# A change to a kernel

A Trainium2 kernel in raw Bass. Each change is traced through the code before it is run; then its result is given, and at the end why.

## The inputs

The reference program's inputs, by name, type and shape:

~~~text
L0_attn_x: float32 [8, 1024, 256]
L0_attn_phase: float32 [4, 256]
L0_attn_Wq: float32 [256, 1024]
L0_attn_bq: float32 [1024]
L0_attn_Wk: float32 [256, 1024]
L0_attn_bk: float32 [1024]
L0_attn_Wv: float32 [256, 1024]
L0_attn_bv: float32 [1024]
L0_attn_Wo: float32 [1024, 256]
L0_attn_bo: float32 [256]
L0_ffn_router_w: float32 [8, 256]
L0_ffn_router_b: float32 [8]
L0_ffn_temperature: float32 [1]
L0_ffn_wg: float32 [8, 256, 512]
L0_ffn_wp: float32 [8, 256, 512]
L0_ffn_wo: float32 [8, 512, 256]
~~~

## The kernel

This version passes the check below. Parts that the changes do not touch are left out, as marked.

~~~python
from contextlib import ExitStack
import concourse.bass as bass
from concourse import mybir
F32 = mybir.dt.float32
F32R = mybir.dt.float32r
I32 = mybir.dt.int32
ALU = mybir.AluOpType
ACT = mybir.ActivationFunctionType
AX = mybir.AxisListType
NB, S, D, H = 8, 1024, 256, 4
E, F = 8, 512
N = NB * S
NT = N // 128
# ... lines 14 to 18 left out
class Chain:
    def __init__(self, eng, sem):
        self.eng, self.sem, self.n = eng, sem, 0
    def __call__(self, ins):
        self.n += 1
        ins.then_inc(self.sem, 1)
        self.eng.wait_ge(self.sem, self.n)
def program(nc, x, phase, Wq, bq, Wk, bk, Wv, bv, Wo, bo, rw, rb, temp, wg, wp, wo, out):
    ctx = ExitStack()
    def sb(name, shape, dt=F32):
        return ctx.enter_context(nc.sbuf_tensor(name, shape, dt))
    def sem(name):
        return ctx.enter_context(nc.semaphore(name))
    with ctx:
# ... lines 33 to 40 left out
        WM = sb("WM", [128, 24576])
        X = WM[:, 0:NT * D].rearrange("p (n d) -> p n d", d=D)
# ... lines 43 to 45 left out
        AUX = sb("AUX", [128, 8192])
        Wv_s = WM[:, 16384:18432].rearrange("p (k n) -> p k n", k=2)
        Wst = [[WM[:, 20480 + 1024 * (2 * w + k):21504 + 1024 * (2 * w + k)] for k in range(2)] for w in range(2)]
        big = [AUX[:, 512 * i:512 * i + 512] for i in range(12)]
# ... lines 50 to 54 left out
        QT = WM[:, 0:16384].rearrange("p (x c n) -> p x c n", x=4, c=2)
        XB = sb("XB", [128, 4, D])
        XH = sb("XH", [128, 2, 512], F32R)
        XL = sb("XL", [128, 2, 512], F32R)
        XTJ = sb("XTJ", [128, 2, 4, 128])
        UN = sb("UN", [128, 3, 512])
        US = sb("US", [128, 3, 4, D])
        TM = sb("TM", [128, 512])
        AB = sb("AB", [128, 2, 512])
        AT = sb("AT", [128, 2, 128])
# ... lines 65 to 68 left out
        XG = AUX[:, 0:512].rearrange("p (a d) -> p a d", a=2)
        XGT = AUX[:, 512:1024].rearrange("p (a k n) -> p a k n", a=2, k=2)
        GR = AUX[:, 1024:1536]
        HS = AUX[:, 1536:2560].rearrange("p (a f) -> p a f", a=2)
        HT = AB[:, :, :].rearrange("p a (c n) -> p a c n", c=4)
# ... lines 74 to 83 left out
        ident = sb("ident", [128, 128])
# ... lines 85 to 90 left out
        pht = sb("pht", [128, 8])
        php = sb("php", [128, 4, 8])
        trig = sb("trig", [128, 2, 8])
        bqk = sb("bqk", [128, 2, 8])
        bcs = sb("bcs", [128, 2, 2, 8])
        rstd = sb("rstd", [128, NT])
        slot_m, slot_p, mark, gate = (big[11][:, 128 * i:128 * i + 128].rearrange("p (k n) -> p k n", k=2)
                                      for i in range(4))
        WvT = US[:, 0:2, :, :].rearrange("p a c d -> p (a c) d")
        Wo_s = XB[:, :, :], XTJ[:, :, :, :].rearrange("p k (a j) r -> p (k a) (j r)", a=2)
        c4 = US[0:4, 2, :, :].rearrange("p c d -> p (c d)")
        bvT = AT[:, 0, 0:8]
        eoff = sb("eoff", [128, NW], I32)
        iom_i = eoff
        iom = big[10][:, 0:NM]
        iom_f = big[10][:, 136:136 + NW]
        ior_f = big[10][:, 272:400]
        ior_i = UN[:, 0, 0:128].bitcast(I32)
        eh = sb("eh", [128, H, H])
# ... lines 110 to 116 stand in the diff
        i8 = sb("i8", [128, 2, E], I32)
        SS = sb("SS", [128, 2, 16])
        SE = sb("SE", [128, 2, 16])
        SA = sb("SA", [128, 4, 16])
        sx = sb("sx", [128, 3, 4])
        nmr = UN[:, 0, 192:192 + NT]
        mean = UN[:, 1, 0:NT]
# ... lines 124 to 129 stand in the diff
            q, c = divmod(g, 24)
            if c < 16:
                return ((0, 1, 2, 4, 5) if q <= QE else (0, 1, 2, 6, 7))[c % 5]
            return (c - 15) % 3
        held, prior = {}, {}
        for g in range(24 * NQ):
            prior[g] = held.get(bank(g))
            held[bank(g)] = g
# ... lines 138 to 143 stand in the diff
        s_const = sem("s_const")
        s_io = sem("s_io")
        s_pc = sem("s_pc")
        s_vc, s_ac = sem("s_vc"), sem("s_ac")
        s_sinv, s_sina, s_trig = sem("s_sinv"), sem("s_sina"), sem("s_trig")
# ... lines 149 to 156 stand in the diff
        s_wgl, s_wol = sem("s_wgl"), sem("s_wol")
        s_xb, s_xt, s_xtc, s_xtd = sem("s_xb"), sem("s_xt"), sem("s_xtc"), sem("s_xtd")
        s_ch, s_ca, s_cd = sem("s_ch"), sem("s_ca"), sem("s_cd")
        s_s, s_sm1, s_sub, s_exp, s_atc, s_mx, s_ro = (
            sem(n) for n in ("s_s", "s_sm1", "s_sub", "s_exp", "s_atc", "s_mx", "s_ro"))
        s_uw = [sem(f"s_uw{i}") for i in range(3)]
        s_us = [sem(f"s_us{i}") for i in range(3)]
        s_rs = [sem("s_rs0"), sem("s_rs1")]
        s_g = [sem("s_g0"), sem("s_g1")]
        s_gt, s_gtc, s_u, s_gr, s_h, s_ht, s_htc, s_dn, s_ye = (
            sem(n) for n in ("s_gt", "s_gtc", "s_u", "s_gr", "s_h", "s_ht", "s_htc", "s_dn", "s_ye"))
        s_y = [sem("s_y0"), sem("s_y1")]
        s_cl, s_ct, s_cg = (sem(n) for n in ("s_cl", "s_ct", "s_cg"))
        s_e1, s_et, s_eg, s_e2, s_eo, s_es = (sem(n) for n in ("s_e1", "s_et", "s_eg", "s_e2", "s_eo", "s_es"))
        s_wsp, s_md, s_xtj, s_gi = (sem(n) for n in ("s_wsp", "s_md", "s_xtj", "s_gi"))
        s_ml = [sem(f"s_ml{j}") for j in range(4)]
        s_o = sem("s_o")
        s_sa2, s_pm = sem("s_sa2"), sem("s_pm")
# ... lines 175 to 205 left out
        def _(e):
# ... lines 207 to 210 left out
            for j in range(2):
                e.dma_start(Wo_s[j], Wo[512 * j:512 * j + 512, :].rearrange("(c p) n -> p c n", p=128)).then_inc(s_wo, 16)
# ... lines 213 to 219 left out
            e.wait_ge(s_mc, 18)
            for j in range(4):
                e.dma_start(brow_d[8 * j:8 * j + 8, :].rearrange("(g a) n -> g (a n)", g=4),
                            c4[:, 256 * j:256 * j + 256]).then_inc(s_c4d, 16)
            def load_xb(q):
                e.wait_ge(s_x[q], 48)
                e.wait_ge(s_xt, 2 * q)
# ... lines 227 to 289 left out
            def segment(q0, q1):
# ... lines 291 to 322 left out
                else:
                    e.wait_ge(s_ch, 24 * NQ)
# ... lines 325 to 338 left out
            store_c(NQ - 1)
            e.wait_ge(s_o, 64 * (NQ - QE))
            e.wait_ge(s_es, 64 * QE)
# ... lines 342 to 347 stand in the diff
            ch(e.memset(ones[:, :], 1.0))
            e.affine_select(out=upper, in_=ones[:, :], compare_op=ALU.is_gt, fill=0.0,
                            base=0, pattern=[[1, 128]], channel_multiplier=-1).then_inc(s_const, 1)
            e.memset(eps[:, :], 1e-5).then_inc(s_const, 1)
            e.iota(iom_i[:, :], [[1, NW]], base=0, channel_multiplier=0)
            e.iota(ioe_i[:, :], [[-1, E]], base=E, channel_multiplier=0)
# ... lines 354 to 361 left out
            e.drain().then_inc(s_io, 1)
            def xtj(q):
# ... lines 364 to 369 stand in the diff
                            XTJ[:, k, 2 * j:2 * j + 2, :],
                            XH[:, k, :].bitcast(F32).rearrange("p (r j) -> p j r", j=4)[:, 2 * j:2 * j + 2, :],
                            XL[:, k, :].bitcast(F32).rearrange("p (r j) -> p j r", j=4)[:, 2 * j:2 * j + 2, :], ALU.add)
                    ins.then_inc(s_xtj, 1)
            def marks(n):
                for k in range(2):
# ... lines 376 to 380 left out
                    e.tensor_scalar(rank1h[:, j % 16, :], ior_f, slot_p[:, k, n:n + 1], mark[:, k, n:n + 1],
                                    ALU.is_equal, ALU.mult).then_inc(s_oa, 1)
# ... lines 383 to 385 left out
            for n in range(NT):
# ... lines 387 to 406 left out
            def total(q):
# ... lines 408 to 413 left out
                for i in range(4):
                    for k, y in enumerate((y1, y2)):
                        ins = e.tensor_tensor(y[:, i, :], y[:, i, :], GP[:, i, k, q, None].broadcast_to([128, D]),
                                              ALU.mult)
                ch(ins)
                for i in range(4):
                    ins = e.tensor_tensor(y1[:, i, :], y1[:, i, :], y2[:, i, :], ALU.add)
                ch(ins)
                for i in range(4):
                    ins = e.tensor_tensor(y1[:, i, :], y1[:, i, :], xn[:, i, :], ALU.add)
                ins.then_inc(s_et if q < QE else s_ct, 1)
            def result(n):
# ... lines 426 to 429 left out
                ch(e.tensor_tensor(r, r, y2[:, i, :], ALU.mult))
# ... lines 431 to 443 left out
                    finish(q - 1)
        @block.scalar
# ... lines 446 to 463 stand in the diff
                e.activation(v, v, ACT.Sqrt, bias=eps[:, 0:1]).then_inc(s_sd, 1)
            def routed(i):
                e.wait_ge(s_rt, i + 1)
                if i >= 2:
                    e.wait_ge(s_rm, i - 1)
                e.activation(RT[:, i % 2, 0:512], (bT, bH)[i % 2][:, :], ACT.Copy).then_inc(s_rtc, 1)
            e.wait_ge(s_const, 3)
            deviation(0)
            for i in range(NT // 2):
                g = i // 4
                if i % 4 == 0:
                    e.wait_ge(s_ln, g + 1)
                elif i % 4 == 2 and g < 7:
                    deviation(g + 1)
# ... lines 478 to 490 stand in the diff
                o, i, f = ((ex, t, ACT.Exp), (sm[2], sm[1], ACT.Ln),
                           (ex, t, ACT.Exp), (sm[2], bP[:, 128:192], ACT.Ln))[k]
                if k == 3:
                    e.wait_ge(s_sp, 3 * it + 3)
                else:
                    e.wait_ge(s_sv, 6 * it + (1, 2, 5)[k])
                e.activation(o, i, f).then_inc(s_sa, 1)
# ... lines 498 to 507 stand in the diff
                    k, g, jp = j // 8, j // 2 % 4, j % 2
# ... lines 509 to 518 stand in the diff
                if q < QE:
                    e.wait_ge(s_et, q + 1)
                    e.activation(cE2, cE1, ACT.Silu).then_inc(s_eg, 1)
                else:
# ... lines 523 to 538 stand in the diff
                    for c in range(24):
                        e.wait_ge(s_ch, 24 * q + c + 1)
                        b = ps[bank(24 * q + c)][:, :]
                        if c < 16:
                            x, i = c // 8, c % 8
                            e.activation(QT[:, 2 * x, i % 2, :].rearrange("p (t h) -> p t h", h=H)[:, :, i // 2], b,
                                         ACT.Identity, bias=bcs[:, x, 0, i:i + 1],
                                         scale=trig[:, 0, i:i + 1]).then_inc(s_ca, 1)
                        else:
# ... lines 548 to 550 left out
                            e.activation(UN[:, w % 3, :], b, ACT.Copy).then_inc(s_ca, 1)
                        if 24 * q + c in side:
                            side[24 * q + c]()
                        if q > QE and c == 18:
                            silu(q - 1)
                        if q + 1 < q1 and c in (17, 20):
                            xt(q + 1, c // 20)
# ... lines 558 to 565 left out
            e.wait_ge(s_trig, 1)
            segment(0, QE)
            def gt(m):
# ... lines 569 to 571 left out
                e.activation(XGT[:, m % 2, :, :].rearrange("p k n -> p (k n)"), mX[:, 0:256],
                             ACT.Copy).then_inc(s_gtc, 1)
# ... lines 574 to 578 left out
            def ht(m):
# ... lines 580 to 582 left out
                e.activation(HT[:, m % 2, :, :].rearrange("p c n -> p (c n)"), mH[:, :], ACT.Copy).then_inc(s_htc, 1)
            def ye(m):
# ... lines 585 to 587 left out
                e.activation(YS[:, m % 2, :], mY[m % 2][:, 0:256], ACT.Copy).then_inc(s_ye, 1)
            gt(0)
            for m in range(NM + 2):
# ... lines 591 to 596 left out
                if m >= NM:
                    xt(QE, m - NM)
                if m >= 2:
                    ye(m - 2)
            segment(QE, NQ)
# ... lines 602 to 608 stand in the diff
                    if i >= 3:
                        e.wait_ge(s_wvtc, i - 2)
                    for c in range(2):
                        for k in range(2):
                            col = 128 * (2 * i + c)
# ... lines 614 to 627 stand in the diff
                        mm = e.transpose((bT, bH)[i % 2][:, 256 * k + 128 * n:256 * k + 128 * n + 128],
# ... lines 629 to 648 stand in the diff
                e.wait_ge(s_sv, 6 * it + (3, 4, 6)[k])
                if k == 0:
                    mm = e.transpose(bP[0:64, 0:128], sm[3], ident[:, :])
                elif k == 1:
                    mm = e.matmul(bP[:, 256:320], ones[0:64, :], sm[5][0:64, :], start=True, stop=True)
                else:
                    mm = e.matmul(bP[:, 128:192], ones[:, :], sm[6], start=True, stop=True)
                mm.then_inc(s_sp, 1)
            def sink_end():
# ... lines 658 to 685 stand in the diff
                    e.wait_ge(s_xb, 32 * q)
                if n:
                    e.wait_ge(s_xtd, n)
                src = XB if q else X
# ... lines 690 to 695 stand in the diff
                    e.wait_ge(s_ca, o + 1)
                    e.wait_ge(s_cd, 16 * (o // 24) + min(o % 24 + 1, 16))
# ... lines 698 to 701 left out
                return ps[bank(n)]
            def scores(n):
                if n >= 2:
                    e.wait_ge(s_sm1, n - 1)
                for c in range(4):
                    col = 128 * (4 * (n % 4) + c)
                    for x in range(2):
                        for h in range(2):
                            mm = e.matmul(pS[n % 2][:, 128 * c:128 * c + 128], QT[:, x, h, col:col + 128],
                                          QT[:, 2 + x, h, col:col + 128], start=(x == h == 0), stop=(x == h == 1))
                mm.then_inc(s_s, 1)
            def mix(n):
# ... lines 714 to 719 left out
                for c in range(4):
                    mm = e.matmul(pM(n)[32 * c:32 * c + 32, :],
                                  AT[:, n % 2, 32 * c:32 * c + 32], US[:, n % 3, c, :], start=True, stop=True)
                mm.then_inc(s_mx, 1)
            def place(js):
                for j in js:
                    e.wait_ge(s_oa, 3 * (j // 4) + min(j % 4, 2) + 1)
                    e.wait_ge(s_ob, 2 * (j // 4) + (2 if j % 4 == 3 else 1))
                    e.matmul(pD[:, 0:NW], rank1h[:, j % 16, :], tile1h[:, j % 16, :],
                             start=(j == 0), stop=(j == 2 * NT - 1)).then_inc(s_od, 1)
            def weigh():
                e.wait_ge(s_sel, 1)
                gv = gate.rearrange("p k (b h z) -> p k b h z", b=NB, h=H)
                for i in range(4):
                    for h in range(H):
                        mm = e.matmul(pD[:, 32 * i:32 * i + 32], seli[:, h, i, :], gv[:, :, :, h, :],
# ... lines 736 to 744 stand in the diff
                    for c in range(24):
                        b = ring(24 * q + c)
                        if c < 16:
                            for k in range(2):
                                for w, xx in ((WH, XH), (WH, XL), (WL, XH)):
                                    mm = e.matmul(b[:, :], w[:, k, 128 * c:128 * c + 128], xx[:, k, :],
                                                  start=(k == 0 and w is WH and xx is XH), stop=(k == 1 and w is WL))
                        else:
                            if c == 16:
                                e.wait_ge(s_xtj, 2 * q + 2)
# ... lines 755 to 759 left out
                            for k in range(2):
                                mm = e.matmul(b[:, :], XTJ[:, k, a // 2, :], M_s[:, k, 512 * a:512 * a + 512],
                                              start=(k == 0), stop=(k == 1))
                        mm.then_inc(s_ch, 1)
                        if 24 * q + c in side:
                            side[24 * q + c]()
                        place(lists.get((q, c), ()))
                        if q > q0 and c in (18, 20, 22, 23):
# ... lines 768 to 783 left out
            e.wait_ge(s_mc, 18)
            segment(0, QE)
            off = {}
            def gt(m):
# ... lines 788 to 790 left out
                for k in range(2):
                    mm = e.transpose(mX[:, 128 * k:128 * k + 128], XG[:, m % 2, 128 * k:128 * k + 128], ident[:, :])
                mm.then_inc(s_gt, 1)
            regs = [e.alloc_register(f"eo{i}") for i in range(4)]
            def up(m):
# ... lines 796 to 800 left out
                for b, base in ((mG[m % 2], 0), (mP[m % 2], 16384)):
                    for k in range(2):
                        mm = e.matmul(b[:, :], XGT[:, m % 2, k, :], WM[:, bass.ds(off[m] + (base + 512 * k), 512)],
                                      start=(k == 0), stop=(k == 1))
                mm.then_inc(s_u, 1)
            def ht(m):
# ... lines 807 to 809 left out
                for c in range(4):
                    mm = e.transpose(mH[:, 128 * c:128 * c + 128], HS[:, m % 2, 128 * c:128 * c + 128], ident[:, :])
                mm.then_inc(s_ht, 1)
            def down(m):
                if m == 0:
                    e.wait_ge(s_wol, 16 * E)
# ... lines 816 to 818 left out
                for c in range(4):
                    mm = e.matmul(mY[m % 2][:, 0:256], HT[:, m % 2, c, :],
                                  WM[:, bass.ds(off[m] + (8192 + 256 * c), 256)], start=(c == 0), stop=(c == 3))
                mm.then_inc(s_dn, 1)
            e.wait_ge(s_wgl, 32 * E)
# ... lines 824 to 828 left out
            for m in range(NM + 2):
# ... lines 830 to 835 left out
                if m >= NM:
                    xt(QE, m - NM)
# ... lines 838 to 842 left out
        def _(e):
            ch = Chain(e, s_vc)
            TWO_PI_HI, TWO_PI_LO = 6.28125, 0.0019353071795864769
# ... lines 846 to 865 stand in the diff
            ch(e.tensor_reduce(mask8[:, :], maskt[:, :].rearrange("p (a t) -> p t a", t=8), AX.X, ALU.add))
            def stats(q):
                e.wait_ge(s_x[q], 16)
                for i in range(4):
                    ins = e.bn_stats(st[:, 4 * q + i, :], X[:, 4 * q + i, :])
                return ins
            def moments(g):
# ... lines 873 to 876 left out
                e.tensor_scalar(mean[:, o], mean[:, o], 0.5, None, ALU.mult)
                ch(e.scalar_tensor_tensor(rstd[:, o], rstd[:, o], 0.25, rstd[:, o], ALU.mult, ALU.mult))
                e.scalar_tensor_tensor(tA[:, o], tA[:, o], 1.0 / D, rstd[:, o], ALU.mult, ALU.add).then_inc(s_var, 1)
            def scales(g):
                o = slice(8 * g, 8 * g + 8)
                e.wait_ge(s_sd, g + 1)
# ... lines 883 to 892 stand in the diff
                e.wait_ge(s_qk, 64)
# ... lines 894 to 899 stand in the diff
            def bie(a):
                return a.rearrange("p (b i e) -> p b i e", b=NB, i=8)
            def over_e(a):
                return a[:, :, None].broadcast_to([128, NT, E])
            def over_n(a):
                return a[:, None, :].broadcast_to([128, NT, E])
            def over_i(a):
                return a.rearrange("p (b e) -> p b e", e=E)[:, :, None, :].broadcast_to([128, NB, 8, E])
            side = {}
            e.wait_ge(s_io, 1)
            ch(e.tensor_copy(iom[:, :], iom_i[:, 0:NM]))
            ch(e.tensor_copy(ioe[:, :], ioe_i))
# ... lines 912 to 933 stand in the diff
                    e.tensor_tensor(ne(t), ne(sc), over_e(m64), ALU.subtract).then_inc(s_sv, 1)
                elif k == 1:
                    e.wait_ge(s_sa, 4 * it + 1)
                    e.tensor_reduce(s64, ne(ex), AX.X, ALU.add).then_inc(s_sv, 1)
                elif k == 2:
                    e.wait_ge(s_sa, 4 * it + 2)
                    ch(e.tensor_tensor(ne(sc), ne(t), over_e(l64), ALU.subtract))
                    e.tensor_reduce(cm, sc.rearrange("p (b i e) -> p b e i", b=NB, i=8), AX.X,
                                    ALU.max).then_inc(s_sv, 1)
                elif k == 3:
                    e.wait_ge(s_sp, 3 * it + 1)
                    ch(e.tensor_reduce(cmx[0:64, 0:1], bP[0:64, 0:128], AX.X, ALU.max))
                    e.tensor_scalar(dg[0:64, :], ident[0:64, 0:64], cmx[0:64, 0:1], None, ALU.mult).then_inc(s_sv, 1)
                elif k == 4:
                    e.wait_ge(s_sp, 3 * it + 2)
                    e.tensor_tensor(bie(t), bie(sc), over_i(bP[:, 256:320]), ALU.subtract).then_inc(s_sv, 1)
                elif k == 5:
                    e.wait_ge(s_sa, 4 * it + 3)
                    e.tensor_reduce(cs, ex.rearrange("p (b i e) -> p b e i", b=NB, i=8), AX.X,
                                    ALU.add).then_inc(s_sv, 1)
                else:
                    e.wait_ge(s_sa, 4 * it + 4)
                    ins = e.tensor_tensor(bie(sc), bie(t), over_i(l64), ALU.subtract)
                    if it + 1 < ITERS:
                        ch(ins)
# ... lines 959 to 965 stand in the diff
                ch(e.tensor_reduce(v, ne(g), AX.X, ALU.max))
                ch(e.tensor_tensor(ne(t), ne(g), over_e(v), ALU.is_equal))
                ch(e.tensor_tensor(ne(t), ne(t), over_n(ioe[:, :]), ALU.mult))
                ch(e.tensor_reduce(f, ne(t), AX.X, ALU.max))
                ch(e.tensor_tensor(ne(oh), over_n(ioe[:, :]), over_e(f), ALU.is_equal))
            def gates():
                e.wait_ge(s_sa, 4 * ITERS + 1)
                ch(e.tensor_reduce(s64, ne(ex), AX.X, ALU.add))
                ch(e.tensor_scalar(s64, s64, 1e-8, None, ALU.add))
                ch(e.reciprocal(m64, s64))
                ch(e.tensor_tensor(ne(ex), ne(ex), over_e(m64), ALU.mult))
            def top1():
                top(ex, v1, f1, oh1)
                ch(e.scalar_tensor_tensor(sc, oh1, -4.0, ex, ALU.mult, ALU.add))
            def top2():
                top(sc, v2, f1, oh2)
# ... lines 982 to 984 left out
                ch(e.reciprocal(rec, den))
                e.tensor_tensor(gate[:, 0, :], v1, rec, ALU.mult)
                e.tensor_tensor(gate[:, 1, :], v2, rec, ALU.mult)
            def ranks():
# ... lines 989 to 999 left out
                ch(e.tensor_tensor_scan(tend, one[:, 0:8], ntf, 0.0, ALU.mult, ALU.add))
                ch(e.tensor_tensor(tst, tend, ntf, ALU.subtract))
                ch(e.scalar_tensor_tensor(off, tst, 128.0, e8, ALU.mult, ALU.subtract))
                ch(e.tensor_tensor(ne(pos), ne(bG[:, :]), t.rearrange("p (e n) -> p n e", e=E), ALU.add))
                ch(e.tensor_tensor(ne(pos), ne(pos), over_n(off), ALU.add))
            def slotted(k, oh):
                p = sm[13].bitcast(I32)
                ch(e.tensor_tensor(t, oh, pos, ALU.mult))
                ch(e.tensor_reduce(m64, ne(t), AX.X, ALU.add))
# ... lines 1009 to 1013 left out
                ins = e.tensor_copy(slot_p[:, k, :], lo)
                if k == 0:
                    ch(ins)
                else:
                    ins.then_inc(s_disp, 1)
            def experts():
                tend = sm[12][:, 16:24]
                em3 = em.rearrange("p (m e) -> p m e", e=7)
                ch(e.tensor_tensor(em3, iom[:, :, None].broadcast_to([128, NM, 7]),
# ... lines 1023 to 1050 stand in the diff
            def soft_a(n):
                e.wait_ge(s_s, n + 1)
                e.tensor_tensor(TM[:, :].rearrange("p (c t g) -> p c t g", c=4, g=H),
                                pS[n % 2][:, :].rearrange("p (c t g) -> p c t g", c=4, g=H), diag,
                                ALU.mult).then_inc(s_sm1, 1)
                e.wait_ge(s_sm1, n + 1)
                ch(e.tensor_reduce(g4(SS, n), TM[:, :].rearrange("p (c t g) -> p c g t", c=4, g=H), AX.X, ALU.add))
                ch(e.tensor_reduce(sx[:, 0, :], g4(SS, n), AX.X, ALU.max))
                e.tensor_tensor(g4(SS, n), g4(SS, n), sx[:, 0, :, None].broadcast_to([128, 4, 4]),
                                ALU.subtract).then_inc(s_sub, 1)
            def soft_b(n):
                e.wait_ge(s_exp, n + 1)
                ch(e.tensor_reduce(sx[:, 1, :], g4(SE, n), AX.X, ALU.add))
                ch(e.reciprocal(sx[:, 2, :], sx[:, 1, :]))
                e.tensor_tensor(SA[:, n % 4, :].rearrange("p (c g) -> p c g", g=H), g4(SE, n),
                                sx[:, 2, :, None].broadcast_to([128, 4, 4]), ALU.mult).then_inc(s_sa2, 1)
            def spread(n):
                e.wait_ge(s_sa2, n + 1)
                ch(e.tensor_tensor(AC[:, 0, :].rearrange("p (c t g) -> p c t g", c=4, g=H),
                                   SA[:, n % 4, :].rearrange("p (c g) -> p c g", g=H)[:, :, None, :]
                                   .broadcast_to([128, 4, 8, H]),
                                   mask8[:, None, :, None].broadcast_to([128, 4, 8, H]), ALU.mult))
# ... lines 1073 to 1077 left out
                e.tensor_tensor(AT[:, n % 2, :].rearrange("p (c r h) -> p c r h", c=4, h=H),
# ... lines 1079 to 1081 left out
                                ALU.mult).then_inc(s_atc, 1)
            def biased(n):
# ... lines 1084 to 1087 left out
                e.tensor_tensor(u, u, BR[:, None, :].broadcast_to([128, 4, D]), ALU.add).then_inc(s_ub, 1)
# ... lines 1089 to 1099 left out
            def marks(gs):
                e.wait_ge(s_disp, 1)
                for g in gs:
                        if g >= 4:
                            e.wait_ge(s_od, 4 * g - 12)
                        e.tensor_tensor(tile1h[:, 4 * (g % 4):4 * (g % 4) + 4, :].rearrange("p (n k) m -> p n k m", k=2),
                                        iom_f[:, None, None, :].broadcast_to([128, 2, 2, NW]),
                                        slot_m[:, :, 2 * g:2 * g + 2].rearrange("p k n -> p n k")[:, :, :, None]
                                        .broadcast_to([128, 2, 2, NW]), ALU.is_equal).then_inc(s_ob, 1)
                        e.tensor_scalar(rank1h[:, (4 * g + 3) % 16, :], ior_f, slot_p[:, 1, 2 * g + 1:2 * g + 2],
                                        mark[:, 1, 2 * g + 1:2 * g + 2], ALU.is_equal, ALU.mult).then_inc(s_ob, 1)
            def listed():
                e.wait_ge(s_od, 2 * NT)
# ... lines 1113 to 1117 left out
                e.tensor_tensor(none, none, dum, ALU.mult)
# ... lines 1119 to 1126 left out
                for h in range(H):
                    ins = e.tensor_tensor(seli[:, h, :, :].rearrange("p i (r a) -> p (i r) a", a=H),
                                          ident[:, :, None].broadcast_to([128, 128, H]),
# ... lines 1130 to 1138 stand in the diff
                    for c in range(24):
                        if c < 16:
                            e.wait_ge(s_ca, 24 * q + c + 1)
                            x, i = c // 8, c % 8
                            e.tensor_scalar(QT[:, 2 * x + 1, i % 2, :].rearrange("p (t h) -> p t h", h=H)[:, :, i // 2],
                                            ps[bank(24 * q + c)][:, :], bqk[:, x, i:i + 1], trig[:, 1, i:i + 1],
                                            ALU.add, ALU.mult).then_inc(s_cd, 1)
                        if 24 * q + c in side:
                            side[24 * q + c]()
                        if q > q0:
# ... lines 1149 to 1158 left out
                        if q + 1 < q1 and c in (17, 20):
                            xt(q + 1, c // 20)
# ... lines 1161 to 1183 left out
            for m in range(NM):
# ... lines 1185 to 1187 left out
                e.tensor_tensor(HS[:, m % 2, :], GR[:, :], mP[m % 2][:, :], ALU.mult).then_inc(s_h, 1)
# ... lines 1189 to 1207 left out
~~~

## The check

Each version is built for the chip and then run in the instruction-level simulator with its race detector on. The run must end, and the outputs must be finite and agree with the reference within bounds. A version can fail by a data race, a semaphore race, a deadlock, NaN or inf, wrong values, a read of memory that it has not written, or a refusal by the build. The simulator fills memory that was never written with NaN and refuses most reads of bytes that still belong to an earlier tile.

## Change 1, to the kernel above

~~~diff
--- before.py
+++ after.py
@@ -110,7 +110,7 @@
         GP = sb("GP", [128, 4, 2, NQ])
         ioe_i = UN[:, 0, 128:136].bitcast(I32)
         ioe = sb("ioe", [128, E])
-        rwT = sb("rwT", [128, 2, E])
+        rwT = big[0][:, 0:64].rearrange("p (k e) -> p k e", k=2)
         rb_b = sb("rb_b", [128, E])
         tmp_b = sb("tmp_b", [128, 2])
         eps = sb("eps", [128, 1])
@@ -124,6 +124,7 @@
         tA = UN[:, 1, 64:64 + NT]
         st = UN[:, 1, 128:128 + 6 * NT].rearrange("p (n s) -> p n s", s=6)
         RT = AB
+        RS = TM[:, :].rearrange("p (a n) -> p a n", a=2)
         ps = [ctx.enter_context(nc.psum_tensor(f"ps{i}", [128, 512], F32)) for i in range(8)]
         pXT, pS, pD = ps[3], ps[4:6], ps[7]
         def bank(g):
@@ -138,6 +139,7 @@
         def pM(n):
             return ps[6][:, 256 * (n % 2):256 * (n % 2) + 256] if n < 4 * QE else ps[6 + n % 2][:, 0:256]
         bT, bH, bP, bG = ps[4:8]
+        mb = ps[0], ps[1], ps[2], ps[4], ps[5]
         mG, mP, mX, mH, mY = ps[0:2], ps[2:4], ps[4], ps[5], ps[6:8]
         s_wv, s_wo, s_qk, s_ph, s_sm = (sem(n) for n in ("s_wv", "s_wo", "s_qk", "s_ph", "s_sm"))
         s_x = [sem(f"s_x{i}") for i in range(NQ)]
@@ -149,8 +151,8 @@
         s_c4d, s_b3, s_ub = (sem(n) for n in ("s_c4d", "s_b3", "s_ub"))
         s_wvt, s_wvtc, s_m, s_mc = sem("s_wvt"), sem("s_wvtc"), sem("s_m"), sem("s_mc")
         s_var, s_sd, s_xn = sem("s_var"), sem("s_sd"), sem("s_xn")
-        s_ln, s_rm = sem("s_ln"), sem("s_rm")
-        s_rt, s_rtc, s_rtd = sem("s_rt"), sem("s_rtc"), sem("s_rtd")
+        s_ln, s_rm, s_re, s_r = sem("s_ln"), sem("s_rm"), sem("s_re"), sem("s_r")
+        s_rt, s_rtc, s_sc, s_rw0, s_rwl = (sem(n) for n in ("s_rt", "s_rtc", "s_sc", "s_rw0", "s_rwl"))
         s_sv, s_sa, s_sp = sem("s_sv"), sem("s_sa"), sem("s_sp")
         s_disp, s_eoff = sem("s_disp"), sem("s_eoff")
         s_dum, s_oa, s_ob, s_od, s_sel, s_gp = (sem(n) for n in ("s_dum", "s_oa", "s_ob", "s_od", "s_sel", "s_gp"))
@@ -342,6 +344,7 @@
         @block.gpsimd
         def _(e):
             ch = Chain(e, s_pc)
+            e.memset(big[0][:, 0:64], 0.0).then_inc(s_rw0, 1)
             ch(e.memset(ident[:, :], 0.0))
             e.affine_select(out=ident[:, :], in_=ident[:, :], compare_op=ALU.not_equal, fill=1.0,
                             base=0, pattern=[[-1, 128]], channel_multiplier=1).then_inc(s_const, 1)
@@ -364,6 +367,8 @@
                 e.wait_ge(s_xtd, 2 * q + 2)
                 if q:
                     e.wait_ge(s_ch, 24 * q)
+                else:
+                    e.wait_ge(s_m, 18)
                 for k in range(2):
                     for j in range(2):
                         ins = e.tensor_tensor(
@@ -446,18 +451,16 @@
         def _(e):
             ch = Chain(e, s_ac)
             with nc.allow_non_contiguous_dma(reason="small transposed vectors"):
+                e.wait_ge(s_rw0, 1)
+                for k in range(2):
+                    e.dma_start(rwT[:, k, 0:E], rw[:, 128 * k:128 * k + 128].rearrange("e p -> p e")).then_inc(s_rwl, 16)
                 e.dma_start(pht[:, :], phase.rearrange("h (c p) -> p (h c)", p=128)).then_inc(s_ph, 16)
                 e.dma_start(bqk[:, 0, :], bq.rearrange("(c p) -> p c", p=128)).then_inc(s_ph, 16)
                 e.dma_start(bqk[:, 1, :], bk.rearrange("(c p) -> p c", p=128)).then_inc(s_ph, 16)
                 e.dma_start(bvT, bv.rearrange("(c p) -> p c", p=128)).then_inc(s_sm, 16)
                 e.dma_start(bo_b[:, :], bo.partition_broadcast(128)).then_inc(s_sm, 16)
-                for k in range(2):
-                    e.dma_start(rwT[:, k, :], rw[:, 128 * k:128 * k + 128].rearrange("e p -> p e")).then_inc(s_sm, 16)
                 e.dma_start(rb_b[:, :], rb.partition_broadcast(128)).then_inc(s_sm, 16)
                 e.dma_start(tmp_b[:, 0:1], temp.partition_broadcast(128)).then_inc(s_sm, 16)
-            e.wait_ge(s_sinv, 1)
-            e.activation(trig[:, 1, :], php[:, 1, :], ACT.Sin)
-            e.activation(trig[:, 0, :], php[:, 2, :], ACT.Sin).then_inc(s_sina, 1)
             def deviation(g):
                 e.wait_ge(s_var, g + 1)
                 v = tA[:, 8 * g:8 * g + 8]
@@ -478,13 +481,23 @@
                 for n in (2 * i, 2 * i + 1):
                     e.activation(X[:, n, :], X[:, n, :], ACT.Identity, bias=nmr[:, n:n + 1],
                                  scale=rstd[:, n:n + 1]).then_inc(s_xn, 1)
-                if i % 4:
+                if i:
                     routed(i - 1)
-                if i == 5:
-                    for k in range(4):
-                        e.wait_ge(s_wvt, k + 1)
-                        e.activation(WvT[:, 2 * k:2 * k + 2, :].rearrange("p c n -> p (c n)"), ps[k % 3][:, :],
-                                     ACT.Copy).then_inc(s_wvtc, 1)
+            routed(NT // 2 - 1)
+            e.wait_ge(s_sinv, 1)
+            e.activation(trig[:, 1, :], php[:, 1, :], ACT.Sin)
+            e.activation(trig[:, 0, :], php[:, 2, :], ACT.Sin).then_inc(s_sina, 1)
+            def xt(q, k):
+                e.wait_ge(s_xt, 2 * q + k + 1)
+                if q:
+                    e.wait_ge(s_ch, 24 * q - 8)
+                    e.wait_ge(s_xtj, 2 * q)
+                e.activation(XH[:, k, :], pXT[:, :], ACT.Copy).then_inc(s_xtc, 1)
+            xt(0, 0)
+            for k in range(4):
+                e.wait_ge(s_wvt, k + 1)
+                e.activation(WvT[:, 2 * k:2 * k + 2, :].rearrange("p c n -> p (c n)"), ps[k % 3][:, :],
+                             ACT.Copy).then_inc(s_wvtc, 1)
             sc, t, ex = big[0], big[1], big[2]
             side = {}
             def sink(it, k):
@@ -498,10 +511,12 @@
             def sink_end():
                 e.wait_ge(s_sv, 6 * ITERS + 1)
                 e.activation(ex, sc, ACT.Exp).then_inc(s_sa, 1)
-            fold = {0: (0, 0), 2: (0, 1), 6: (0, 2), 8: (0, 3), 11: (1, 0), 13: (1, 1), 16: (1, 2)}
-            for c, a in {0: (1, 3), 2: (2, 0), 4: (2, 1), 10: (2, 2), 13: (2, 3)}.items():
+            fold = {0: (0, 1), 3: (0, 2), 6: (0, 3), 8: (1, 0), 10: (1, 1), 14: (1, 2), 16: (1, 3)}
+            for c, a in {1: (2, 0), 3: (2, 1), 12: (2, 2), 17: (2, 3)}.items():
                 side[c] = lambda a=a: sink(*a)
-            side[15] = sink_end
+            side[18] = sink_end
+            sink(0, 0)
+            xt(0, 1)
             for j in range(18):
                 e.wait_ge(s_m, j + 1)
                 if j < 16:
@@ -509,10 +524,10 @@
                     if j == 8:
                         e.wait_ge(s_wsp, 4)
                     e.activation(M_s[:, k, :].rearrange("p (j g o) -> p j g o", j=4, g=4)[:, 2 * jp:2 * jp + 2, g, :],
-                                 ps[j % 6][:, :].rearrange("p (j o) -> p j o", j=2), ACT.Copy).then_inc(s_mc, 1)
+                                 mb[j % 5][:, :].rearrange("p (j o) -> p j o", j=2), ACT.Copy).then_inc(s_mc, 1)
                 else:
                     jp = j - 16
-                    e.activation(c4[:, 512 * jp:512 * jp + 512], ps[j % 6][0:4, :], ACT.Copy).then_inc(s_mc, 1)
+                    e.activation(c4[:, 512 * jp:512 * jp + 512], mb[j % 5][0:4, :], ACT.Copy).then_inc(s_mc, 1)
                 if j in fold:
                     sink(*fold[j])
             def silu(q):
@@ -523,16 +538,8 @@
                     e.wait_ge(s_ct, q - QE + 1)
                     y1, y2, _, _ = cs(q)
                     e.activation(y2, y1, ACT.Silu).then_inc(s_cg, 1)
-            def xt(q, k):
-                e.wait_ge(s_xt, 2 * q + k + 1)
-                if q:
-                    e.wait_ge(s_ch, 24 * q - 8)
-                    e.wait_ge(s_xtj, 2 * q)
-                e.activation(XH[:, k, :], pXT[:, :], ACT.Copy).then_inc(s_xtc, 1)
             def segment(q0, q1):
                 if q0 == 0:
-                    xt(0, 0)
-                    xt(0, 1)
                     for q in range(NQ):
                         e.wait_ge(s_x[q], 48)
                 for q in range(q0, q1):
@@ -602,7 +609,7 @@
         @block.tensor
         def _(e):
             e.wait_ge(s_const, 1)
-            e.wait_ge(s_sm, 16 * 6)
+            e.wait_ge(s_rwl, 32)
             def turned():
                 e.wait_ge(s_wv, 16)
                 for i in range(4):
@@ -614,14 +621,9 @@
                             mm = e.transpose(ps[i % 3][:, 256 * c + 128 * k:256 * c + 128 * k + 128],
                                              Wv_s[:, k, col:col + 128], ident[:, :])
                     mm.then_inc(s_wvt, 1)
-            def evacuated(i):
-                if i % 4 == 3:
-                    e.wait_ge(s_rtd, i // 4 + 1)
-                else:
-                    e.wait_ge(s_rtc, 3 * (i // 4) + i % 4 + 1)
             def rt(i):
                 if i >= 2:
-                    evacuated(i - 2)
+                    e.wait_ge(s_rtc, i - 1)
                 e.wait_ge(s_xn, 2 * i + 2)
                 for n in range(2):
                     for k in range(2):
@@ -629,20 +631,29 @@
                                          X[:, 2 * i + n, 128 * k:128 * k + 128], ident[:, :])
                 mm.then_inc(s_rt, 1)
             def rmm(i):
-                evacuated(i)
+                e.wait_ge(s_rtc, i + 1)
+                g, a = i // 4, 32 * (i % 4)
+                if a == 0 and g >= 3:
+                    e.wait_ge(s_re, g - 2)
+                for k in range(2):
+                    mm = e.matmul(ps[g % 3][a:a + 32, 0:256], rwT[:, k, :], RT[:, i % 2, 256 * k:256 * k + 256],
+                                  start=(k == 0), stop=(k == 1))
+                mm.then_inc(s_rm, 1)
+            def back(g):
+                e.wait_ge(s_re, g + 1)
+                if g >= 2:
+                    e.wait_ge(s_sc, g - 1)
                 for n in range(2):
-                    o = 8 * (2 * i + n)
-                    for k in range(2):
-                        mm = e.matmul(bG[:, o:o + 8], RT[:, i % 2, 256 * k + 128 * n:256 * k + 128 * n + 128], rwT[:, k, :],
-                                      start=(k == 0), stop=(k == 1))
-                mm.then_inc(s_rm, 1)
+                    mm = e.transpose((bP, bG)[g % 2][:, 128 * n:128 * n + 128], RS[:, g % 2, 128 * n:128 * n + 128], ident[:, :])
+                mm.then_inc(s_r, 1)
             for i in range(NT // 2 + 1):
                 if i < NT // 2:
                     rt(i)
                 if i >= 1:
                     rmm(i - 1)
-                if i == 4:
-                    turned()
+                if i >= 6 and i % 4 == 2:
+                    back(i // 4 - 1)
+            back(7)
             e.wait_ge(s_const, 3)
             side = {}
             def sink(it, k):
@@ -658,28 +669,10 @@
                 e.wait_ge(s_sv, 6 * ITERS + 2)
                 e.matmul(bG[:, :], upper, big[5], start=True, stop=True)
                 e.matmul(bP[:, :], ones[:, :], big[5], start=True, stop=True).then_inc(s_sp, 1)
-            fold = {6: (0, 0), 7: (0, 1), 9: (0, 2), 16: (1, 0), 17: (1, 1)}
-            for c, a in {0: (1, 2), 7: (2, 0), 9: (2, 1), 13: (2, 2)}.items():
+            fold = {3: (0, 0), 4: (0, 1), 7: (0, 2), 13: (1, 0), 14: (1, 1), 17: (1, 2)}
+            for c, a in {9: (2, 0), 12: (2, 1), 17: (2, 2)}.items():
                 side[c] = lambda a=a: sink(*a)
             side[23] = sink_end
-            e.wait_ge(s_wvtc, 4)
-            e.wait_ge(s_wo, 32)
-            for j in range(18):
-                if j >= 6:
-                    e.wait_ge(s_mc, j - 5)
-                jp = j % 2
-                wo_r = Wo_s[jp].rearrange("p (j c) o -> p c j o", c=2)
-                for c in range(2):
-                    if j < 16:
-                        k, g = j // 8, j // 2 % 4
-                        mm = e.matmul(ps[j % 6][:, :], WvT[:, 2 * g + c, 128 * k:128 * k + 128], wo_r[:, c, :, :],
-                                      start=(c == 0), stop=(c == 1))
-                    else:
-                        mm = e.matmul(ps[j % 6][0:4, :], bvT[:, c:8:2], wo_r[:, c, :, :],
-                                      start=(c == 0), stop=(c == 1))
-                mm.then_inc(s_m, 1)
-                if j in fold:
-                    sink(*fold[j])
             def xt(q, k):
                 n = 2 * q + k
                 if q and k == 0:
@@ -690,6 +683,28 @@
                 for i in range(4):
                     mm = e.transpose(pXT[:, 128 * i:128 * i + 128], src[:, i, 128 * k:128 * k + 128], ident[:, :])
                 mm.then_inc(s_xt, 1)
+            xt(0, 0)
+            turned()
+            e.wait_ge(s_sm, 16 * 4)
+            xt(0, 1)
+            e.wait_ge(s_wvtc, 4)
+            e.wait_ge(s_wo, 32)
+            for j in range(18):
+                if j >= 5:
+                    e.wait_ge(s_mc, j - 4)
+                jp = j % 2
+                wo_r = Wo_s[jp].rearrange("p (j c) o -> p c j o", c=2)
+                for c in range(2):
+                    if j < 16:
+                        k, g = j // 8, j // 2 % 4
+                        mm = e.matmul(mb[j % 5][:, :], WvT[:, 2 * g + c, 128 * k:128 * k + 128], wo_r[:, c, :, :],
+                                      start=(c == 0), stop=(c == 1))
+                    else:
+                        mm = e.matmul(mb[j % 5][0:4, :], bvT[:, c:8:2], wo_r[:, c, :, :],
+                                      start=(c == 0), stop=(c == 1))
+                mm.then_inc(s_m, 1)
+                if j in fold:
+                    sink(*fold[j])
             def ring(n):
                 o = prior[n]
                 if o is not None:
@@ -736,9 +751,6 @@
                                       start=(h == 0), stop=(h == 3))
                 mm.then_inc(s_gp, 1)
             def segment(q0, q1):
-                if q0 == 0:
-                    xt(0, 0)
-                    xt(0, 1)
                 for q in range(q0, q1):
                     e.wait_ge(s_xtc, 2 * q + 2)
                     e.wait_ge(s_xtd, 2 * q + 2)
@@ -846,20 +858,22 @@
             MAGIC = 12582912.0
             PI = 3.1415925
             t0, r, t2 = php[:, 0, :], php[:, 1, :], php[:, 2, :]
-            e.wait_ge(s_ph, 48)
-            ch(e.tensor_scalar(t0, pht[:, :], 0.15915494309189535, None, ALU.mult))
-            ch(e.tensor_scalar(t0, t0, MAGIC, None, ALU.add))
-            ch(e.tensor_scalar(t0, t0, -MAGIC, None, ALU.add))
-            ch(e.scalar_tensor_tensor(r, t0, -TWO_PI_HI, pht[:, :], ALU.mult, ALU.add))
-            ch(e.scalar_tensor_tensor(r, t0, -TWO_PI_LO, r, ALU.mult, ALU.add))
-            ch(e.tensor_scalar(r, r, -PI, PI, ALU.max, ALU.min))
-            ch(e.scalar_tensor_tensor(t2, r, -1.0, r, ALU.mult, ALU.max))
-            e.tensor_scalar(t2, t2, -1.0, 1.5707963267948966, ALU.mult, ALU.add).then_inc(s_sinv, 1)
-            e.wait_ge(s_sina, 1)
-            for a in range(2):
-                for b in range(2):
-                    ins = e.tensor_tensor(bcs[:, a, b, :], bqk[:, a, :], trig[:, b, :], ALU.mult)
-            ins.then_inc(s_trig, 1)
+            def angles():
+                e.wait_ge(s_ph, 48)
+                ch(e.tensor_scalar(t0, pht[:, :], 0.15915494309189535, None, ALU.mult))
+                ch(e.tensor_scalar(t0, t0, MAGIC, None, ALU.add))
+                ch(e.tensor_scalar(t0, t0, -MAGIC, None, ALU.add))
+                ch(e.scalar_tensor_tensor(r, t0, -TWO_PI_HI, pht[:, :], ALU.mult, ALU.add))
+                ch(e.scalar_tensor_tensor(r, t0, -TWO_PI_LO, r, ALU.mult, ALU.add))
+                ch(e.tensor_scalar(r, r, -PI, PI, ALU.max, ALU.min))
+                ch(e.scalar_tensor_tensor(t2, r, -1.0, r, ALU.mult, ALU.max))
+                e.tensor_scalar(t2, t2, -1.0, 1.5707963267948966, ALU.mult, ALU.add).then_inc(s_sinv, 1)
+            def rotations():
+                e.wait_ge(s_sina, 1)
+                for a in range(2):
+                    for b in range(2):
+                        ins = e.tensor_tensor(bcs[:, a, b, :], bqk[:, a, :], trig[:, b, :], ALU.mult)
+                ins.then_inc(s_trig, 1)
             e.wait_ge(s_const, 1)
             e.tensor_reduce(maskt[:, :], ident[:, :].rearrange("p (t h) -> p t h", h=H), AX.X, ALU.add)
             ch(e.tensor_reduce(maskr[:, :], ident[:, :].rearrange("p (r a) -> p r a", a=16), AX.X, ALU.add))
@@ -883,10 +897,15 @@
                 ch(e.reciprocal(rstd[:, o], tA[:, o]))
                 e.scalar_tensor_tensor(nmr[:, o], mean[:, o], -1.0, rstd[:, o], ALU.mult, ALU.mult).then_inc(s_ln, 1)
             def routed(g):
-                i = 4 * g + 3
-                e.wait_ge(s_rt, i + 1)
-                e.wait_ge(s_rm, i - 1)
-                e.tensor_copy(RT[:, i % 2, 0:512], (bT, bH)[i % 2][:, :]).then_inc(s_rtd, 1)
+                e.wait_ge(s_rm, 4 * g + 4)
+                if g >= 2:
+                    e.wait_ge(s_r, g - 1)
+                e.tensor_copy(RS[:, g % 2, :], ps[g % 3][:, 0:256]).then_inc(s_re, 1)
+            def scored(g):
+                e.wait_ge(s_r, g + 1)
+                e.tensor_tensor(SC[:, 64 * g:64 * g + 64].rearrange("p (a n e) -> p n a e", a=4, n=2),
+                                (bP, bG)[g % 2][:, 0:256].rearrange("p (n a e) -> p n a e", n=2, a=4)[:, :, :, 0:E],
+                                rb_b[:, None, None, :].broadcast_to([128, 2, 4, E]), ALU.add).then_inc(s_sc, 1)
             def split(i):
                 w, k = i // 2, i % 2
                 cols = slice(1024 * w, 1024 * w + 1024)
@@ -894,6 +913,7 @@
                 ch(e.tensor_copy(WH[:, k, cols], Wst[w][k]))
                 e.tensor_tensor(WL[:, k, cols], Wst[w][k], WH[:, k, cols].bitcast(F32), ALU.subtract).then_inc(s_wsp, 1)
             sc, t, ex, oh1, oh2, sel, tT, cum, one, pos = big[0:10]
+            SC = big[1]
             m64, s64, l64, cm, cmx, dg, cs = sm[0:7]
             def ne(a):
                 return a.rearrange("p (n e) -> p n e", e=E)
@@ -912,22 +932,28 @@
             ch(e.tensor_copy(iom_f, iom_i[:, :]))
             ch(e.tensor_copy(ior_f, ior_i[:, :]))
             ch(e.memset(one, 1.0))
-            e.wait_ge(s_sm, 16 * 6)
-            ch(e.tensor_scalar(tmp_b[:, 0:1], tmp_b[:, 0:1], 0.1, None, ALU.max))
             ch(e.tensor_scalar(mark.bitcast(I32), mark.bitcast(I32), 16, None, ALU.logical_shift_left))
             for g in range(8):
                 stats(2 * g)
+                if g >= 3:
+                    scored(g - 3)
                 if g >= 2:
                     routed(g - 2)
                 ch(stats(2 * g + 1))
                 moments(g)
                 scales(g)
+                if g == 2:
+                    e.wait_ge(s_sm, 16 * 4)
+                    ch(e.tensor_scalar(tmp_b[:, 0:1], tmp_b[:, 0:1], 0.1, None, ALU.max))
+                    ch(e.reciprocal(tmp_b[:, 1:2], tmp_b[:, 0:1]))
+            angles()
+            scored(5)
             routed(6)
+            scored(6)
             routed(7)
-            e.wait_ge(s_rm, NT // 2)
-            ch(e.tensor_tensor(ne(sc), ne(bG[:, :]), over_n(rb_b[:, :]), ALU.add))
-            ch(e.reciprocal(tmp_b[:, 1:2], tmp_b[:, 0:1]))
-            ch(e.tensor_scalar(sc, sc, tmp_b[:, 1:2], None, ALU.mult))
+            scored(7)
+            e.wait_ge(s_sc, 8)
+            ch(e.tensor_scalar(sc, SC, tmp_b[:, 1:2], None, ALU.mult))
             def sink(it, k):
                 if k == 0:
                     ch(e.tensor_reduce(m64, ne(sc), AX.X, ALU.max))
@@ -959,7 +985,7 @@
                         sink(it + 1, 0)
                     else:
                         ins.then_inc(s_sv, 1)
-            for c, a in {1: (1, 6), 3: (2, 1), 5: (2, 2), 7: (2, 3), 9: (2, 4), 11: (2, 5), 14: (2, 6)}.items():
+            for c, a in {2: (2, 1), 4: (2, 2), 8: (2, 3), 11: (2, 4), 13: (2, 5), 17: (2, 6)}.items():
                 side[c] = lambda a=a: sink(*a)
             v1, v2, f1, den, rec = sm[7:12]
             def top(g, v, f, oh):
@@ -1023,28 +1049,31 @@
                                    tend[:, None, 0:7].broadcast_to([128, NM, 7]), ALU.is_ge))
                 ch(e.tensor_reduce(iom[:, :], em3, AX.X, ALU.add))
                 e.tensor_scalar(eoff[:, 0:NM], iom[:, :], 1024.0, None, ALU.mult).then_inc(s_eoff, 1)
-            side[16] = gates
-            side[17] = top1
-            side[19] = top2
+            side[18] = gates
+            side[19] = top1
+            side[21] = top2
             side[23] = ranks
             side[24 + 4] = lambda: slotted(0, oh1)
             side[24 + 10] = lambda: slotted(1, oh2)
             side[48 + 23] = experts
-            sink(0, 0)
-            split(0)
-            sink(0, 1)
-            split(1)
-            for k in range(2, 5):
-                sink(0, k)
-            split(2)
-            sink(0, 5)
-            split(3)
-            sink(0, 6)
-            for k in range(1, 6):
-                sink(1, k)
             def xt(q, k):
                 e.wait_ge(s_xtc, 2 * q + k + 1)
                 e.tensor_tensor(XL[:, k, :], pXT[:, :], XH[:, k, :].bitcast(F32), ALU.subtract).then_inc(s_xtd, 1)
+            sink(0, 0)
+            xt(0, 0)
+            sink(0, 1)
+            split(0)
+            for k in range(2, 5):
+                sink(0, k)
+            split(1)
+            sink(0, 5)
+            split(2)
+            sink(0, 6)
+            xt(0, 1)
+            split(3)
+            rotations()
+            for k in range(1, 7):
+                sink(1, k)
             def g4(a, n):
                 return a[:, n % 2, :].rearrange("p (c g) -> p c g", g=H)
             diag = maskt[:, None, :, None].broadcast_to([128, 4, 32, H])
@@ -1130,9 +1159,10 @@
                                           eh[:, h, None, :].broadcast_to([128, 128, H]), ALU.mult)
                 ins.then_inc(s_sel, 1)
             def segment(q0, q1):
-                xt(q0, 0)
-                xt(q0, 1)
-                if q0 == 0:
+                if q0:
+                    xt(q0, 0)
+                    xt(q0, 1)
+                else:
                     for q in range(NQ):
                         e.wait_ge(s_x[q], 48)
                 for q in range(q0, q1):
~~~

### Trace

1. The hunks in order.
   - `rwT` moves to `big[0][:, 0:64]`, now [128, 2, 32]. `RS` is a view of `TM`. `mb` lists banks 0, 1, 2, 4, 5. Semaphores: `s_rtd` goes; `s_re, s_r, s_sc, s_rw0, s_rwl` come.
   - GpSimd: a memset of `big[0][:, 0:64]`, and `xtj(0)` also waits `s_m` 18.
   - ACT: `rwT` DMAs come first on `s_rwl`, `s_sm` totals 64, Sin moves after the router loop, `routed` takes every i, `xt(0,*)` moves earlier, M copies use `mb`, and the sinkhorn slots move.
   - PE: `rmm` writes [32, 256] strips in `ps[g % 3]`, `back` transposes into `bP/bG`, `xt(0,*)` and `turned` are reordered, folds move.
   - DVE: `angles` and `rotations` become functions, `routed` gets a new body, `scored` is new, the order of `split`, `sink` and `xt` changes.

2. Router weight bytes. `memset(...).then_inc(s_rw0, 1)` precedes ACT's `wait_ge(s_rw0, 1)`, then two DMAs write columns 0:8 of each 32. PE waits `s_rwl` 32, the total of both. Columns 8:32 are zero, so none is NaN. The next writer of `big[0]` is DVE's `tensor_scalar(sc, SC, ...)`, after `scored(7)` waited `s_r` 8. `back(7)` follows every `rmm` on PE. Write-after-read is closed.

3. `s_sm` counts `bvT, bo_b, rb_b, tmp_b`: 4 × 16 = 64. DVE waits 64 at g = 2, before `scored(0)` at g = 3 reads `rb_b`. PE waits 64 before `bvT` is used at j = 16. Both hold.

4. Shapes of `rmm` and `back`. i = 0..31, g = i // 4, a = 32(i % 4). Output rows a..a+31 of `ps[g%3]` are one quadrant; the Trainium skill's PSUM page puts a zero region at bank × written quadrants, so the `start` of one strip leaves the others alone. The four strips fill all 128 partitions before `routed(g)` waits `s_rm` 4g+4. After the transpose, column 128n + 32a + e holds tile 8g+2a+n. `scored` writes `SC` column 64g+16a+8n+e = 8(8g+2a+n)+e. The indexing agrees, and `SC` is 512 wide for 64 × 8 = 512.

5. Bank reuse. Could `rmm(12)` overwrite `ps[0]` while DVE reads group 0? `if a == 0 and g >= 3: e.wait_ge(s_re, g - 2)` requires `s_re` 1, which is `routed(0)`. For g = 7, `ps[1]` waits `s_re` 5, `routed(4)`. `back(g)` into its bank waits `s_sc` g-1, so `scored(g-2)` has read it. `RS` half g%2 is rewritten only after `s_r` g-1. `RT[i%2]` is rewritten after `s_rm` i-1, and `bT/bH` after `s_rtc` i-1. `turned` reuses `ps[0..2]` after `back(7)` waited `s_re` 8. Every pair is ordered.

6. Router deadlock. At DVE g = 3, `scored(0)` needs `back(0)` at PE i = 6, needing `s_re` 1 (`routed(0)`, done at g = 2) and `s_xn` 14, whose scale is from `scales(1)`. `routed(1)` needs `s_rm` 8, at PE i = 8, after `rt(8)` needs `s_xn` 18 from `scales(2)`, done. `scales(3)` needs `deviation(3)` at ACT i = 10, which needs `routed(8)` first. At the tail, `scored(5)` needs `back(5)` at i = 26 with `s_re` 6 (g = 7) and `s_sc` 4 (g = 6); `routed(7)` needs `s_rm` 32 at i = 32, and `scored(7)` needs `back(7)`. ACT's `s_sinv` comes from `angles()`, ahead of `scored(5)`. No cycle.

7. Early `xt`. PE `xt(0,0)` reads `X`, whose `s_xn` was waited up to 64, and writes bank 3. `mb` skips bank 3, and the router uses 0-2 and 4-7. DVE waits `s_xtc` 1 after ACT's copy; PE `xt(0,1)` waits `s_xtd` 1. Before `xt(0,1)` PE needs nothing from a later ACT copy than `s_wvtc` 1 in `turned`, which ACT gives after `xt(0,0)`. This is ordered.

8. Aliasing behind early `xt`. `Wo_s` is `XB` and `XTJ`. `s_xtd` 2 can now arrive before the M matmuls read `Wo_s[1]`; does `xtj(0)` overwrite it? The new `e.wait_ge(s_m, 18)` closes that. `load_xb(1)` waits `s_x[1]` 48 and `s_xt` 2, which is now early, and `XB` is `Wo_s[0]`. The same queue first executes `e.wait_ge(s_mc, 18)`, printed above `load_xb`, and that covers the matmuls of all 18 trips.

9. M banks. PE at j ≥ 5 waits `s_mc` j-4: j = 5 reuses `ps[0]` after copy 0, and j = 17 uses `ps[2]` after copy 12. The first use of `ps[4], ps[5]` follows `s_rtc` 32; of `ps[0]`, `s_wvtc` 4. ACT uses the same `mb[j % 5]`.

10. Sinkhorn folds. `s_sv` has 6 per iteration. ACT (0,0) takes `s_sv` 1; (0,1) at j = 0. DVE k = 2 gives `s_sv` 3; PE (0,0) at j = 3 and (0,1) at j = 4, needing no `s_mc`. ACT (0,2) at j = 3 waits `s_sv` 5, met from those. PE (0,2) at j = 7 needs `s_mc` 3, given. ACT (0,3) at j = 6 waits `s_sp` 3, then j = 8 waits `s_wsp` 4. DVE reaches `split(3)` after `sink(0,6)` (`s_sa` 4, given at j = 6) and `xt(0,1)` (`s_xtc` 2, given before j = 0). Middle: PE (1,0) at j = 13, needs `s_mc` 9 and `s_sv` 9; ACT (1,2) at j = 14 needs PE j = 14. Last: ACT (1,3) at j = 16 waits `s_sp` 6, from PE j = 17, which needs `s_mc` 13. All advance.

11. Segment sides. ACT c=1 → DVE c=2 → ACT c=3 → DVE c=4 gives `s_sv` 15; PE c = 9 needs `s_cd` 5, given before DVE's side at 4. DVE c = 8 needs `s_sp` 7; PE c = 12 needs `s_cd` 8, already 9. DVE c = 11 then ACT c = 12 (`s_sv` 17), DVE c = 13 (`s_sv` 18), PE c = 17, ACT c = 17 (`s_sp` 9), DVE c = 17 (`s_sv` 19), ACT c = 18, DVE `gates` at 18. ACT's side at 17 precedes its `xt(1,0)`, and DVE's side precedes its own. PE's placement of `xt(1,*)` is left out; no printed line forms a cycle with it.

12. Deferred trigonometry. `angles` uses `t0, r, t2`, which no printed line rebinds before its call. `rotations` waits `s_sina` and sets `s_trig` before the segment. `TM` has no other printed user until `soft_a`, on DVE after `s_r` 8. Other waits on `s_sm` or aliases of `TM` in left-out lines cannot be checked.

13. Weighing: no race, starvation or layout fault follows from the printed lines. The riskiest new access is the early `xt(0,1)` releasing overwrites of `Wo_s`, closed by `s_m` 18 on GpSimd and `s_mc` 18 before `load_xb`. The forecast is a pass, with the residual risk in unprinted lines.

Verdict before the run: it passes the check (chance of passing: 80 in 100).

### Result

The version passed the check. It also gave the right result on a Trainium2 chip.

## Why change 1 passed

A near version failed with a data race:

~~~text
RaceCondition: Single-core race (core 0)
WRITE(XTJ) without proper synchronization with prior op READ(XTJ) which is PE instruction #258, but this WRITE is only synchronized with PE instructions through #251.
Prior Instruction I-6464 :  PE Matmult wait:S[s_mc]>=7 out=[dt.float32@ps1_set:[[512, 128], [1, 512]]] in=[dt.float32@XTJ_set:[[1024, 128], [512, 2], [1, 256]], dt.float32@US_set+640:[[3072, 128], [1, 128]]] start_tensor_calc=True stop_tensor_calc=False tile_size=(128, 128) tile_position=(0, 0) 
[cut]
~~~

From that version to this one:

~~~diff
--- before.py
+++ after.py
@@ -368,4 +368,6 @@
                 if q:
                     e.wait_ge(s_ch, 24 * q)
+                else:
+                    e.wait_ge(s_m, 18)
                 for k in range(2):
                     for j in range(2):
~~~

The easiest place to break is the storage of Wo. `Wo_s` is `XB[:, :, :]` and a view of `XTJ`, and PE reads both halves in the M loop. Before, `xt(0, 0)` and `xt(0, 1)` stood in `segment`, after the M loop on PE, so `s_xtd` 2 implied that the M matmuls were done. Now both run before that loop, and `e.wait_ge(s_xtd, 2 * q + 2)` no longer protects `XTJ` from `xtj(0)`. The new `e.wait_ge(s_m, 18)` does: the last M matmul of each of the 18 trips carries `mm.then_inc(s_m, 1)`, and matmuls complete in order by the Trainium skill's TensorE page.

The near version lacked only that wait. Its message names a write to `XTJ` against PE instruction #258, a matmul with `wait:S[s_mc]>=7` into `ps1`: j - 4 = 7 gives j = 11, and `mb[11 % 5]` is `ps[1]`. `US` offset 640 is 2 * 256 + 128, which fits k = 1, g = 1, c = 0. The write was ordered only through #251. Counting back two matmuls a trip, #251 is likely `sink(0, 2)` after j = 7, through `s_sa` 4, on which DVE's `sink(0, 6)` waits just before `xt(0, 1)`.

The `XB` half is kept by `e.wait_ge(s_mc, 18)` ahead of `load_xb`.

The trace in hindsight. The forecast was right. Step 8 decided it: it asked whether `xtj(0)` overwrites `Wo_s[1]` once `s_xtd` 2 can come early, and closed it with the `s_m` 18 wait, the line the near version lacked. The result settles the doubts that step 11 left on the placement of `xt(1,*)` on PE and that step 12 left on `s_sm` and `TM`; both rested on left-out lines. The near version's race is a simulator finding; no chip run of it is shown.

To carry over. When a stage moves ahead of the loop it used to follow on its queue, list each buffer aliased to that loop's operands and check that its later writers wait for the loop itself, as `xtj(0)` does on `s_m` 18, and not only for the moved stage's semaphore.
